# A change to a kernel

A Trainium2 kernel in raw Bass. Each change is traced through the code before it is run; then its result is given, and at the end why.

## The inputs

The reference program's inputs, by name, type and shape:

~~~text
x: float32 [8, 1024, 512]
ctx_1024: float32 [8, 1024, 512]
g_xattn: float32 [1]
g_ffn: float32 [1]
L0_xattn_w_q: float32 [512, 512]
L0_xattn_w_k: float32 [512, 512]
L0_xattn_w_v: float32 [512, 512]
L0_ffn_W1: float32 [2048, 512]
L0_ffn_b1: float32 [2048]
L0_ffn_W2: float32 [512, 2048]
L0_ffn_b2: float32 [512]
~~~

## The kernel

This version passes the check below. Parts that the changes do not touch are left out, as marked.

~~~python
from contextlib import ExitStack
import math
import concourse.bass as bass
from concourse import mybir
ALU = mybir.AluOpType
ACT = mybir.ActivationFunctionType
AX = mybir.AxisListType
F32 = mybir.dt.float32
F16 = mybir.dt.float16
I32 = mybir.dt.int32
P = 128
HI, LO = 0, 1
PASSES = ((HI, HI), (LO, HI), (HI, LO))
def gated_block(nc, x, ctxT, g_xattn, g_ffn, wqT, wkT, wv, w1T, b1c, w2T, b2, out):
    B, _, NQ, DC, QS = ctxT.shape
    S = NQ * QS
    N, D = x.shape
    FC = b1c.shape[1]
    NT = N // P
    TB = S // P
# ... lines 21 to 38 left out
    with es:
# ... lines 40 to 45 left out
        a_s = sb("a_s", [P, 2, DC, D], F16)
        wv_s = sb("wv_s", [P, 2, DC, D], F16)
        raw = sb("raw", [P, DC * S])
        ctx_s = sb("ctx_s", [P, 2, 2, DC, S], F16)
        tT = sb("tT", [P, 2, 2, DC, 2 * P], F16)
        v_s = sb("v_s", [P, 2, 2, TB, D], F16)
        xnT = sb("xnT", [P, 2, 2, DC, 2 * P], F16)
# ... lines 53 to 56 left out
        p32 = sb("p32", [P, S])
        p_s = sb("p_s", [P, 2, 2, S], F16)
        pT = sb("pT", [P, 2, 2, TB, P], F16)
        w1_s = sb("w1_s", [P, DC, FC * P], F16)
        v_work = sb("v_work", [P, 8192], F16)
        vr = sb("vr", [P, 3, D // 2])
        WR = 2
# ... lines 64 to 70 left out
        ones = sb("ones", [P, P])
# ... lines 72 to 83 left out
        cmax = sb("cmax", [P, NQ + 1])
# ... lines 85 to 91 left out
        wqk_in = ctx_s[:, 1, :, :, :].rearrange("p a c s -> p (a c s)").bitcast(F32) \
            .rearrange("p (w c d) -> p w c d", w=2, c=DC)
        prod_in = v_s[:, 1, :, :, :].rearrange("p a t d -> p (a t d)").bitcast(F32) \
            .rearrange("p (w c d) -> p w c d", w=2, c=DC)
        wv32 = prod_in[:, 0]
        raw_q = raw[:, :].rearrange("p (q c s) -> p q c s", q=NQ, c=DC)
# ... lines 98 to 101 left out
        w2_s = raw[:, :].bitcast(F16).rearrange("p (f d) -> p f d", d=D)
        x2_in = v_work[:, :].bitcast(F32).rearrange("p (t d) -> p t d", d=D)
        yT = [ctx_s[:, g].rearrange("p a c s -> p (a c s)")[:, 0:14 * 4 * P]
# ... lines 105 to 123 left out
        s_ps = ps("s_ps", [P, S])
        e_ps = ps("e_ps", [P, S])
        v_ps = ps("v_ps", [P, D])
# ... lines 127 to 130 left out
        vp_a, vp_b, vp_c = e_ps[:, 0:D // 2], v_ps[:, 0:D // 2], e_ps[:, D:D + D // 2]
        vp_b0 = e_ps[:, D + D // 2:2 * D]
        bank_a, bank_b, bank_c = [v_ps[:, :], o_ps[:, :]], m_ps[:, :], t_ps[:, :, :].rearrange("p a n -> p (a n)")
        x_in = [sem(f"x_in{i}") for i in range(8)]
        ctx_in = [sem(f"ctx_in{q}") for q in range(NQ)]
        w_qk_in = [sem(f"w_qk_in{c}") for c in range(DC)]
# ... lines 137 to 144 left out
        ctx_max, ctx_col, ctx_diag = sem("ctx_max"), sem("ctx_col"), sem("ctx_diag")
# ... lines 146 to 184 left out
        wmx = col(C_ALLW + 2, 2 * DC).rearrange("p (w c) -> p w c", w=2)
        wmp, wbound = col(C_ALLW + 2 + 2 * DC, DC), col(C_ALLW + 2 + 3 * DC)
# ... lines 187 to 193 left out
        PLAIN = 2
        NP = (NT - PLAIN * TB) // 2
        SPLIT_AT, PRE_AT, MAIN_AT, LAST_AT = (TB * (PLAIN - 1) + n for n in (4, 5, 6, 7))
        FIRST_SPLITS = {5: (0,), 6: (1, 2), 7: (3,)}
        def pair(t, at):
            u, odd = divmod(t - at, 2)
            return u if not odd and 0 <= u < NP else None
        def ctx_landed(batch, q):
            return 16 * (batch + 1 - q % 2)
        def pair_at(u):
            b, q = PLAIN + u // NQ, u % NQ
            return b, q, b % 2
        def nth_of(u, n):
            return 3 * u + n
        V11, V22, V21 = 1, 2, 3
        B12_DONE, BD_DONE, B21_DONE = 1, 2, 3
        EARLY_MAX = {2: (1, 0), 3: (1, 2)}
        MAX_AT = {2: (1, (1,)), 3: (1, (3,)), 8: (2, (0, 1)), 10: (2, (2,)), 11: (2, (3,))}
        for b in range(PLAIN + 1, B):
            for q, at in enumerate((-3, -1, 1, 3)):
                MAX_AT[TB * (b - 1) + at] = (b, (q,))
        SCALE_AT = {TB * (b - 1) + 4: b for b in range(1, B)}
        W_PLAN = {**{t: "S" for t in range(TB, 2 * TB)}, **{t: "S" for t in range(2 * TB + 1, 3 * TB + 1)},
                  **{t: "T" for t in (29, 30, 32, 37, 38, 40, 45, 46, 53, 54, 55, 56)}}
        TOTAL_SLOTS = {2 * TB: 0, 3 * TB + 1: 1}
        W_LATE = 4
        LATE_UNIT = {0: (0, 1), 1: (2,), 2: (3,)}
        def w_late_at(j):
            return (p32[:, :], p_s[:, 0].rearrange("p a s -> p (a s)").bitcast(F32),
                    p_s[:, 1].rearrange("p a s -> p (a s)").bitcast(F32))[j % 3]
        W_CHUNKS = [(src, dst, k) for src, dst in ((w1T, w1_s), (w2T, w2_s)) for k in range(DC * FC * P // WCH)]
        W_FIRST = NQ * (B - 1 - PLAIN)
        NW = len(W_CHUNKS)
        W_STEPS = []
        for at, kinds in W_PLAN.items():
            for kind in kinds:
                W_STEPS.append((at, kind, sum(k == kind for _, k, _ in W_STEPS)))
        def w_turn(t, kind):
            return [(m, n) for m, (at, k, n) in enumerate(W_STEPS) if at == t and k == kind]
        def w_dst(n):
            _, dst, k = W_CHUNKS[n]
# ... lines 235 to 240 stand in the diff
            return it * (BODY // 2) * 32 + (s // 2 + 2) * 32
        def turned_before(it, s):
            return it * BODY * 16 + 16 * ((s + LN_LEAD) - (s + LN_LEAD) % 2)
        NU, UG = NG * 4, 4
        ORDER = (0, 2, 1, 3)
        TILE = (0, 2, 1, 3)
        FIRST_Y = NT - 7
        B22, B11, B21, T1, T2, T3, T4 = range(7)
        def rows_at(q):
            n = 0 if q < 2 else 3 if q == 2 else 1 + q % 2
            return rows8[n], rows7[n]
        def x2_at(g, i):
            return x_ring[:, 4 + i] if g % 3 == 2 else x2_in[:, (i, (6, 4, 7, 5)[i])[g % 3]]
        X2_SPARE = ctx_s[:, 0].rearrange("p a c s -> p (a c s)")[:, 14 * 4 * P:16 * 4 * P].bitcast(F32)
        def x2_first(e):
            g, i = e // GT, TILE[e % GT]
            if g:
                return x2_at(g, i)
            return (X2_SPARE, g32[:, 1], x_ring[:, 0], x_ring[:, 1])[e]
        def rows_step(g):
            return 0 if g == 1 else 4 * g - 5
        EARLY = 6
        ROWS_Q0 = {rows_step(g): g for g in range(2, NG)}
        ROWS_Q1 = {0: 1, **{rows_step(g) + 1: g for g in range(2, NG)}}
        BIAS = {2: 0, 4: 1, **{rows_step(g) + 2: g for g in range(2, NG)}}
        def t_bank(s):
            if s == -1:
                return o_ps[:, :].rearrange("p (a n) -> p a n", a=2)
            if s == 0:
                return e_ps[:, 0:D].rearrange("p (a n) -> p a n", a=2)
            return t_ps[:, :, :]
        def o_bank(last, s):
            return e_ps[:, 0:D] if last and s == BODY else o_ps[:, :]
        def v_diagonal(par, a, q):
            return v_s[:, par, a, 2 * q:2 * q + 2].rearrange("p t (h n) -> p (t h) n", h=2)[:, 0:4:3]
        block = es.enter_context(nc.Block())
        @block.sync
        def _(sp):
            def load_x(tile):
                sp.dma_start(x_ring[:, tile], x_tiles[tile]).then_inc(x_in[tile], 16)
            for c in range(DC):
                sp.dma_start(wqk_in[:, 0, c], wqT[:, c]).then_inc(w_qk_in[c], 16)
                if c == 0:
                    load_x(0)
            for t in range(2, 4):
                load_x(t)
            def load_ctx(batch, q):
# ... lines 288 to 290 left out
                sp.dma_start(raw_q[:, q], ctx_batches[batch][:, q]).then_inc(ctx_in[q], 16)
            def load_weights(m):
                if m >= WR:
                    _, kind, n = W_STEPS[m - WR]
                    sp.wait_ge(w_summed if kind == "S" else w_ternary, n + 1)
                src, _, k = W_CHUNKS[W_STEPS[m][2]]
                sp.dma_start(w_in[:, m % WR], src[:, k * WCH:(k + 1) * WCH]).then_inc(w_loaded[m % WR], 16)
            def load_late(j):
# ... lines 299 to 306 left out
                src, _, k = W_CHUNKS[n]
# ... lines 308 to 326 left out
            def turn_row(it, s, last=False):
                t = it * BODY + s
                k = t + XT_LEAD
                if s + XT_LEAD >= 4:
                    sp.wait_ge(t_mm, k - 2)
                    sp.sem_inc(turn_free, 1)
                pr, q = ((s + XT_LEAD) // 2) % 2, (s + XT_LEAD) % 2
                turn(k, s % 2, xnT[:, pr, :, :, q * P:(q + 1) * P])
# ... lines 335 to 346 left out
            def slot(it, s, last=False):
                t = it * BODY + s
                if t > 1 and (not last or t + XT_LEAD < NT):
                    turn_row(it, s, last)
                if not last or t + 6 < NT:
                    sp.wait_ge(x2_stored[(s + 6) % 8], it * (BODY // 8) * 16 + ((s - 2) // 8 + 2) * 16)
                    sp.dma_start(x_ring[:, (s + 6) % 8], x_tiles[t + 6]).then_inc(x_in[(s + 6) % 8], 16)
                u = pair(t, PRE_AT)
                if u is not None and u + NQ < NP:
                    load_ctx(PLAIN + 1 + u // NQ, u % NQ)
                if last and t == NT - 8:
                    sp.wait_ge(s_mm, NT - TB)
                    for i in range(8):
                        sp.wait_ge(x2_stored[i], 2 * 16)
                    load_first(0)
                if last and t in (NT - 7, NT - 6, NT - 5):
                    load_first(t - NT + 8)
                if last and t == NT - 4:
                    sp.wait_ge(sums_split, NP)
                    load_second(0)
                    load_second(2)
                if last and t == NT - 3:
                    sp.wait_ge(vp_mm[3], NP)
                    load_second(1)
                    load_second(3)
                if last and t in (FIRST_Y + 3, FIRST_Y + 5):
                    turn_y((t - FIRST_Y - 3) // 2)
                if not last or t < NT:
                    turn_p(it, s)
                for m, (at, _, _) in enumerate(W_STEPS):
                    if at == t + 1:
                        load_weights(m)
                sp.wait_ge(o_done, t + O0)
                sp.dma_start(out_tiles[t - 1], x_ring[:, (s - 1) % 8]).then_inc(x2_stored[(s - 1) % 8], 16)
                if t == 1:
                    for q in range(NQ):
                        load_ctx(1, q)
                for q in FIRST_SPLITS.get(t - 1, ()):
                    load_ctx(2, q)
            for i in range(8):
                sp.sem_inc(x2_stored[i], 16)
            for r in range(2):
                sp.sem_inc(p_turned[r], 32)
            sp.sem_inc(pv_mm, PV0)
            sp.sem_inc(o_done, O0)
            sp.sem_inc(y_done, GT)
            turn_row(0, -4)
            turn_row(0, -3)
# ... lines 395 to 404 stand in the diff
                for s in range(1, BODY + 1):
                    slot(it, s)
            for s in range(1, BODY + 1):
                slot(TURNS - 1, s, last=True)
            for i in range(8):
                sp.wait_ge(x2_stored[i], 16 * (NT // 8 + 1))
            load_group(2)
            for j in range(3):
                load_late(j)
            for g in range(NG):
                if g and g + 2 < NG:
                    sp.wait_ge(y_done, (g + 1) * GT)
                    load_group(g + 2)
                if g + 1 < NG:
                    if g:
                        sp.wait_ge(h_mm[4], g * UG)
                    else:
                        sp.wait_ge(s_mm, NT)
                    turn_y(2 * g + 2)
                    if g == 0:
                        load_late(3)
                    turn_y(2 * g + 3)
                for i in range(GT):
                    sp.wait_ge(y_done, (g + 1) * GT + i + 1)
                    sp.dma_start(out_tiles[g * GT + i], y_out[:, i]).then_inc(y_stored[i], 16)
            for i in range(4):
                sp.wait_ge(y_stored[i], X2_ALL + 16 * NG)
        @block.gpsimd
        def _(pool):
            g = nc.gpsimd
            g.memset(ones[:, :], 1.0).then_inc(consts, 1)
            g.dma_start(b1_s[:, :], b1c).then_inc(b1_in, 16)
            g.dma_start(col(C_G0), g_xattn.partition_broadcast(P)).then_inc(small_in, 16)
            g.dma_start(col(C_G1), g_ffn.partition_broadcast(P)).then_inc(small_in, 16)
            g.memset(minus_half[:, :], -0.5).then_inc(consts, 1)
            g.memset(cmax[:, :], TINY).then_inc(consts, 1)
            g.memset(ident[:, :], 0.0).then_inc(consts, 1)
            g.memset(causal[:, :], 0.0).then_inc(consts, 1)
            pool.wait_ge(consts, 5)
            g.affine_select(out=ident[:, :], in_=ident[:, :], compare_op=ALU.not_equal, fill=1.0, base=0,
                            pattern=[[-1, P]], channel_multiplier=1).then_inc(consts, 1)
            g.affine_select(out=causal[:, :], in_=causal[:, :], compare_op=ALU.is_ge, fill=NEG, base=0,
# ... lines 447 to 456 left out
            def weight_parts():
                b11, b12 = wv32[:, 0:2, 0:D // 2], wv32[:, 0:2, D // 2:D]
                b21, b22 = wv32[:, 2:4, 0:D // 2], wv32[:, 2:4, D // 2:D]
                pool.wait_ge(w_v_in, 16 * DC)
# ... lines 461 to 466 left out
            def ctx_parts(u):
                b, q, _ = pair_at(u)
                a11, a12 = raw_q[:, q, 0:2, 0:P], raw_q[:, q, 2:4, 0:P]
                a21, a22 = raw_q[:, q, 0:2, P:2 * P], raw_q[:, q, 2:4, P:2 * P]
                pool.wait_ge(ctx_in[q], ctx_landed(b, q))
# ... lines 472 to 564 left out
        def _(act):
            a = nc.scalar
            for c in range(DC):
# ... lines 568 to 570 left out
            for c in range(DC):
                act.dma_start(wv32[:, c], wv[:, c]).then_inc(w_v_in, 16)
            def ctx_upper(batch, par, q):
                act.wait_ge(ctx_scaled, batch + 1)
                cols = slice(q * 2 * P, (q + 1) * 2 * P)
                a.activation(ctx_s[:, par, HI, :, cols], raw_q[:, q], ACT.Copy,
                             scale=csc[:, :]).then_inc(ctx_hi, 1)
# ... lines 578 to 600 left out
            def v12_upper(u):
                _, q, par = pair_at(u)
                act.wait_ge(vp_mm[3], u + 1)
                a.activation(v_s[:, par, HI, 2 * q, D // 2:D], vp_a, ACT.Copy, scale=V_DOWN).then_inc(vb_hi, 1)
            def vd_upper(u):
                _, q, par = pair_at(u)
# ... lines 607 to 609 left out
            def v21_upper(u):
                _, q, par = pair_at(u)
                act.wait_ge(vb_sum, nth_of(u, V21))
                a.activation(v_s[:, par, HI, 2 * q + 1, 0:D // 2], vr[:, 2], ACT.Copy, scale=V_DOWN).then_inc(vb_hi, 1)
            def softmax(it, s):
# ... lines 615 to 619 left out
                a.activation(p32[:, 0:w], s_ps[:, 0:w], ACT.Exp, bias=ebias[:, r:r + 1],
                             scale=esc[:, (s // TB) % 2:(s // TB) % 2 + 1],
                             accum_out=rowsum[:, r:r + 1]).then_inc(p_exp, 1)
# ... lines 623 to 625 left out
            def sum_weight(m, n):
                act.wait_ge(w_loaded[m % WR], 16 * (m // WR + 1))
                a.activation(w_junk(n), w_in[:, m % WR], ACT.Abs, accum_out=wsum[:, n:n + 1]).then_inc(w_summed, 1)
# ... lines 629 to 639 left out
            def v_upper(it, s):
                j, par = (s + 1) % TB, ((s + 1) // TB) % 2
                act.wait_ge(v_mm, it * BODY + s + 2)
                a.activation(v_s[:, par, HI, j], v_ps[:, :], ACT.Copy, scale=V_DOWN).then_inc(v_hi, 1)
            def slot(it, s, last=False):
# ... lines 645 to 658 left out
                    v_first(pre)
                if tail is not None:
                    v21_upper(tail)
                if not last or t + LN_LEAD < NT:
                    rows_upper(it, s)
                for q in FIRST_SPLITS.get(t, ()):
                    ctx_upper(1, 1, q)
                if t == 4:
                    weight_parts_upper()
                if t + 1 < PLAIN * TB:
                    v_upper(it, s)
                if t == 1:
                    ctx_upper(0, 0, 3)
                if pre == 0:
                    v_first(pre)
                if main is not None:
                    v12_upper(main)
                    vd_upper(main)
                if split is not None:
                    b, q, par = pair_at(split)
                    ctx_upper(b, par, q)
                for m, n in w_turn(t, "S"):
                    sum_weight(m, n)
                if last and t in (FIRST_Y + 2, FIRST_Y + 4):
                    y_upper((t - FIRST_Y) // 2 - 1)
            def unit_copy(U):
                act.wait_ge(h_mm[1], U + 1)
                a.activation(rr[:, R1], bank_a[U % 2], ACT.Copy).then_inc(r1_out, 1)
            def y_upper(q):
                r8, r7 = rows_at(q)
                act.wait_ge(y_comb, 4 * q + 4)
                if q == 1:
                    act.wait_ge(y_turned[0], 16)
                if q == 2:
                    for i in range(2):
                        act.wait_ge(x_turned[i], 16 * NT)
                if q >= 4:
                    act.wait_ge(y_turned[q % 2], 16 * (q // 2))
                a.activation(r7[:, HI].rearrange("p o n -> p (o n)"), r8[:, 1:8].rearrange("p o n -> p (o n)"),
                             ACT.Copy).then_inc(y_hi, 1)
            def wv_bound():
                act.wait_ge(w_v_in, 16 * DC)
# ... lines 701 to 708 stand in the diff
            rows_upper(0, -4)
            wv_bound()
            act.wait_ge(a_scaled, 1)
            for m in range(DC):
                act.wait_ge(a_mm, m + 1)
                a.activation(a_s[:, HI, m], a_ps[m], ACT.Copy, scale=col(C_SA)).then_inc(a_hi, 1)
                if m == 1:
                    rows_upper(0, -3)
            ctx_bound(0)
            rows_upper(0, -2)
# ... lines 719 to 729 stand in the diff
            slot(0, 0)
            ctx_upper(0, 0, 2)
            for it in range(TURNS - 1):
                for s in range(1, BODY + 1):
                    slot(it, s)
            for s in range(1, BODY + 1):
                slot(TURNS - 1, s, last=True)
            def gelu(U, n, j, half, src):
                f = U % UG * 4 + j
                a.activation(g32n[:, j, half * 2 * P:(half + 1) * 2 * P], src, ACT.Gelu, bias=b1_s[:, f:f + 1],
                             scale=1.0 / YN).then_inc(g_act, 1)
            def upper(U, n, needs):
                j = ORDER[n]
                act.wait_ge(g_act, 8 * U + needs)
                a.activation(g_s[:, U % 2, j, HI], g32n[:, j], ACT.Copy, scale=col(C_SG)).then_inc(g_hi, 1)
            def halves(src, p):
                return src[:, p * 2 * P:(p + 1) * 2 * P]
            def unit_top(U):
                if U == 0:
                    act.wait_ge(h_mm[6], U + 1)
                    a.activation(rr[:, R2], bank_a[U % 2], ACT.Copy).then_inc(r2_out, 1)
                act.wait_ge(c11_sum, U + 1)
                if U:
                    act.wait_ge(g_split, 4 * U - 2)
                for p in range(2):
                    gelu(U, p, 2 * p, 0, halves(rr[:, R1], p))
                if U:
                    act.wait_ge(h_mm[6], U + 1)
                    a.activation(rr[:, R2], bank_a[U % 2], ACT.Copy).then_inc(r2_out, 1)
                act.wait_ge(c12_sum, U + 1)
                for p in range(2):
                    gelu(U, 2 + p, 2 * p, 1, halves(rr[:, R2], p))
                upper(U, 0, 3)
                act.wait_ge(h_mm[7], U + 1)
                a.activation(rr[:, R3], bank_a[U % 2], ACT.Copy).then_inc(r3_out, 1)
                upper(U, 1, 4)
            def unit_end(U):
                act.wait_ge(c22_sum, U + 1)
                if U:
                    act.wait_ge(g_split, 4 * U)
                for p in range(2):
                    gelu(U, 4 + p, 2 * p + 1, 1, halves(rr[:, R3], p))
# ... lines 772 to 791 left out
        def _(dve):
            v = nc.vector
            links = [0]
            def linked(ins):
                links[0] += 1
                ins.then_inc(link, 1)
                dve.wait_ge(link, links[0])
            def power_scale(mx, pw, scale, top):
                linked(v.tensor_scalar(mx, mx, TINY, None, ALU.max))
                linked(v.tensor_scalar(pw.bitcast(I32), mx.bitcast(I32), 0x7F800000, None, ALU.bitwise_and))
                linked(v.reciprocal(scale, pw))
                linked(v.tensor_scalar(scale, scale, top, None, ALU.mult))
            def ctx_lower(batch, par, q):
                dve.wait_ge(ctx_hi, 4 * batch + q + 1)
                cols = slice(q * 2 * P, (q + 1) * 2 * P)
                v.scalar_tensor_tensor(out=ctx_s[:, par, LO, :, cols], in0=raw_q[:, q], scalar=csc[:, :],
                                       in1=ctx_s[:, par, HI, :, cols], op0=ALU.mult,
                                       op1=ALU.subtract).then_inc(ctx_split, 1)
            def weights_max(c):
                dve.wait_ge(w_qk_in[c], 32)
                v.tensor_reduce(wmx[:, :, c], wqk_in[:, :, c], AX.X, ALU.max,
                                apply_absolute_value=True).then_inc(wqk_max, 1)
            def bound_product():
                dve.wait_ge(wqk_max, DC)
                linked(v.tensor_tensor(wmp[:, :], wmx[:, 0], wmx[:, 1], ALU.mult))
                v.tensor_reduce(wbound[:, :], wmp[:, :], AX.X, ALU.add).then_inc(a_bound, 1)
            def scale_product():
                dve.wait_ge(a_bound_all, 1)
                linked(v.tensor_copy(col(C_MA), BOUND))
                power_scale(col(C_MA), col(C_PA), col(C_SA), TOP)
                v.tensor_scalar(col(C_EA), col(C_PA), 1.0 / (XN * T_DOWN * TOP * TOP_V * math.sqrt(D)), None,
                                ALU.mult).then_inc(a_scaled, 1)
            def product_lower():
                for m in range(DC):
                    dve.wait_ge(a_hi, m + 1)
                    v.scalar_tensor_tensor(out=a_s[:, LO, m], in0=a_ps[m], scalar=col(C_SA), in1=a_s[:, HI, m],
                                           op0=ALU.mult, op1=ALU.subtract).then_inc(a_split, 1)
            def wv_max():
                dve.wait_ge(b1_in, 16)
                v.tensor_reduce(col(C_BMAX), b1_s[:, :], AX.X, ALU.max, apply_absolute_value=True).then_inc(wmax, 1)
                dve.wait_ge(wmax, 2)
                for w in range(2):
                    v.tensor_scalar(dg[:, w], ident[:, :], col(C_WMAX + w), None, ALU.mult).then_inc(w_diag, 1)
            def scale_wv():
                dve.wait_ge(wmax_all, 1)
                linked(v.tensor_reduce(col(C_ALLW, 2), MAXES.rearrange("p (w n) -> p w n", w=2), AX.X, ALU.max))
                linked(v.tensor_scalar(col(C_ALLW + 1), col(C_ALLW + 1), float(D), None, ALU.add))
                power_scale(col(C_ALLW, 2), col(C_PW, 2), col(C_SW, 2), TOP_V)
                v.tensor_scalar(col(C_SG), col(C_SG), G_TOP / TOP_V, None, ALU.mult).then_inc(wv_scaled, 1)
            def gates():
                dve.wait_ge(tanh_done, 1)
                linked(v.tensor_scalar(col(C_FW), col(C_PW), col(C_TANH0), 1.0 / (P_UP * V_DOWN * TOP_V * TOP_V),
                                       ALU.mult, ALU.mult))
                linked(v.tensor_scalar(col(C_FG), col(C_PG), col(C_TANH1), 1.0 / G_TOP, ALU.mult, ALU.mult))
                dve.wait_ge(b2_in, 16)
                linked(v.tensor_scalar(b2_row[:, :], b2_row[:, :], col(C_TANH1), None, ALU.mult))
                linked(v.tensor_scalar(fsc[:, 0:1], col(C_FW), col(C_CP), None, ALU.mult))
            def wv_lower():
                dve.wait_ge(wv_hi, 1)
                v.scalar_tensor_tensor(out=wv_s[:, LO], in0=wv32, scalar=col(C_SW), in1=wv_s[:, HI],
                                       op0=ALU.mult, op1=ALU.subtract).then_inc(wv_split, 1)
            def ctx_quarter(batch, q):
# ... lines 854 to 859 stand in the diff
                v.scalar_tensor_tensor(out=wvt[:, LO, k].rearrange("p k c n -> p (k c n)"),
                                       in0=wvt32[:, k].rearrange("p k c n -> p (k c n)"), scalar=col(C_SW),
                                       in1=wvt[:, HI, k].rearrange("p k c n -> p (k c n)"), op0=ALU.mult,
                                       op1=ALU.subtract).then_inc(wvt_split, 1)
            def ctx_parts_lower(u):
                dve.wait_ge(sums_hi, u + 1)
                v.scalar_tensor_tensor(out=ctx_sums[:, LO].rearrange("p k c n -> p (k c n)"),
                                       in0=sums32[:, :].rearrange("p k c n -> p (k c n)"), scalar=csc[:, :],
                                       in1=ctx_sums[:, HI].rearrange("p k c n -> p (k c n)"), op0=ALU.mult,
                                       op1=ALU.subtract).then_inc(sums_split, 1)
            def v11(u):
                dve.wait_ge(vp_mm[2], u + 1)
                dve.wait_ge(vr_out, nth_of(u, 1))
                v.tensor_tensor(vr[:, 0], vr[:, 0], vp_b if u else vp_b0, ALU.add).then_inc(vb_sum, 1)
            def v22(u):
                dve.wait_ge(vp_mm[7], u + 1)
                dve.wait_ge(vr_out, nth_of(u, 3))
                v.tensor_tensor(vr[:, 1], vr[:, 1], vp_c, ALU.add).then_inc(vb_sum, 1)
            def v21(u):
                dve.wait_ge(vp_mm[4], u + 1)
                dve.wait_ge(vr_out, nth_of(u, 2))
                v.tensor_tensor(vr[:, 2], vr[:, 2], vp_c, ALU.add).then_inc(vb_sum, 1)
            def v12_lower(u):
                _, q, par = pair_at(u)
                dve.wait_ge(vb_hi, nth_of(u, B12_DONE))
                v.scalar_tensor_tensor(out=v_s[:, par, LO, 2 * q, D // 2:D], in0=vp_a, scalar=V_DOWN,
                                       in1=v_s[:, par, HI, 2 * q, D // 2:D], op0=ALU.mult,
                                       op1=ALU.subtract).then_inc(vb_split, 1)
            def vd_lower(u):
                _, q, par = pair_at(u)
                dve.wait_ge(vb_hi, nth_of(u, BD_DONE))
                v.scalar_tensor_tensor(out=v_diagonal(par, LO, q), in0=vr[:, 0:2], scalar=V_DOWN,
                                       in1=v_diagonal(par, HI, q), op0=ALU.mult,
                                       op1=ALU.subtract).then_inc(vb_split, 1)
            def v21_lower(u):
                _, q, par = pair_at(u)
                dve.wait_ge(vb_hi, nth_of(u, B21_DONE))
                v.scalar_tensor_tensor(out=v_s[:, par, LO, 2 * q + 1, 0:D // 2], in0=vr[:, 2], scalar=V_DOWN,
                                       in1=v_s[:, par, HI, 2 * q + 1, 0:D // 2], op0=ALU.mult,
                                       op1=ALU.subtract).then_inc(vb_split, 1)
            def ctx_diagonal(batch):
                dve.wait_ge(ctx_max, batch + 1)
                v.tensor_reduce(ccol[:, :], cmax[:, :], AX.X, ALU.max).then_inc(ctx_col, 1)
                dve.wait_ge(ctx_col, batch + 1)
                v.tensor_scalar(dg[:, 0], ident[:, :], ccol[:, :], None, ALU.mult).then_inc(ctx_diag, 1)
            def scale_first_ctx():
                dve.wait_ge(ctx_max_all, 1)
                linked(v.tensor_reduce(col(C_CM), MAXES[:, 0:P], AX.X, ALU.max))
                power_scale(col(C_CM), col(C_CP), col(C_CR), TOP_V)
                v.tensor_copy(csc[:, :], col(C_CR)).then_inc(ctx_scaled, 1)
                linked(v.tensor_scalar(esc[:, 0:1], col(C_EA), col(C_CP), None, ALU.mult))
# ... lines 911 to 920 left out
            def ctx_scale(batch, par, nth):
                dve.wait_ge(ctx_max_all, batch + 1)
                def after(ins, n):
                    ins.then_inc(link, 1)
                    dve.wait_ge(link, nth * 4 + links[0] + n)
                after(v.tensor_reduce(col(C_CM), MAXES[:, 0:P], AX.X, ALU.max), 1)
# ... lines 927 to 933 left out
            def t_lower(it, s):
                pr, h = ((s + T_LEAD) // 2) % 2, s % 2
                dve.wait_ge(t_hi, it * BODY + s + T_LEAD + 1)
                v.scalar_tensor_tensor(out=tT[:, pr, LO, 2 * h:2 * h + 2], in0=t_bank(s), scalar=T_DOWN,
                                       in1=tT[:, pr, HI, 2 * h:2 * h + 2], op0=ALU.mult,
                                       op1=ALU.subtract).then_inc(t_split, 1)
            def v_lower(it, s):
                j, par = (s + 1) % TB, ((s + 1) // TB) % 2
                dve.wait_ge(v_hi, it * BODY + s + 2)
                v.scalar_tensor_tensor(out=v_s[:, par, LO, j], in0=v_ps[:, :], scalar=V_DOWN,
                                       in1=v_s[:, par, HI, j], op0=ALU.mult,
                                       op1=ALU.subtract).then_inc(v_split, 1)
            def first_stats(k):
                dve.wait_ge(x_in[k], 16)
                if k >= 2:
                    dve.wait_ge(xn_ready, k - 1)
                v.bn_stats(bn6[:, k % 2], x_ring[:, k]).then_inc(bn_done, 1)
                dve.wait_ge(bn_done, k + 1)
                ln_variance(k, k % 2)
            def first_rows(k):
                ln_rows(k, k % 2, x_ring[:, k], False)
            def slot(it, s, last=False):
# ... lines 956 to 963 left out
                if live:
# ... lines 965 to 968 left out
                    v.tensor_reduce(negmax[:, r:r + 1], s_ps[:, 0:(i + 1) * P], AX.X, ALU.max,
# ... lines 970 to 990 left out
                if not last or t < NT - T_LEAD:
                    t_lower(it, s)
# ... lines 993 to 1041 left out
                if t in MAX_AT:
                    batch, quarters = MAX_AT[t]
                    for q in quarters:
                        ins = ctx_quarter(batch, q)
                    if quarters[-1] == NQ - 1:
                        ins.then_inc(ctx_max, 1)
# ... lines 1048 to 1057 left out
                if t in TOTAL_SLOTS:
                    w = TOTAL_SLOTS[t]
                    dve.wait_ge(w_summed, (w + 1) * NW // 2)
                    v.tensor_reduce(wtot[:, w:w + 1], wsum[:, w * NW // 2:(w + 1) * NW // 2], AX.X,
# ... lines 1062 to 1129 left out
                                           in1=x2_at(g, i), op0=ALU.mult,
                                           op1=ALU.add).then_inc(y_done, 1)
            def thresholds():
                dve.wait_ge(w_total_all, 2)
                for w, (th, nth) in enumerate(((C_TH1, C_NTH1), (C_TH2, C_NTH2))):
                    v.tensor_scalar(col(th), TOTALS[:, w:w + 1], 0.5 / (D * FC * P), 0.5e-8, ALU.mult,
                                    ALU.max).then_inc(w_thresh, 1)
                    dve.wait_ge(w_thresh, 2 * w + 1)
                    v.tensor_scalar(col(nth), col(th), -1.0, None, ALU.mult).then_inc(w_thresh, 1)
                dve.wait_ge(w_thresh, 4)
            def ternary(m, n, src, loaded, count):
                w = n // (NW // 2)
                th, nth = ((C_TH1, C_NTH1), (C_TH2, C_NTH2))[w]
                if n == 0:
                    thresholds()
                dve.wait_ge(loaded, count)
                if n:
                    dve.wait_ge(w_ternary, n)
                if w:
                    dve.wait_ge(sums_made, 4 * (W_FIRST + (n - NW // 2) // 2 + 1))
                neg = w_neg[:, :]
                if n == NW - W_LATE - 1:
                    neg = w_in[:, (m + 1) % WR].bitcast(F16)[:, 0:WCH]
                if n >= NW - W_LATE:
                    neg = pT[:, 0, 0].rearrange("p j n -> p (j n)")
                v.tensor_scalar(neg, src, col(nth), None, ALU.is_lt).then_inc(w_negs, 1)
                v.tensor_scalar(w_dst(n), src, col(th), None, ALU.is_gt).then_inc(w_negs, 1)
                dve.wait_ge(w_negs, 2 * n + 2)
                v.tensor_tensor(w_dst(n), w_dst(n), neg, ALU.subtract).then_inc(w_ternary, 1)
            weights_max(0)
            first_stats(0)
            weights_max(1)
            first_rows(0)
            first_stats(1)
            weights_max(2)
            first_rows(1)
            weights_max(3)
            bound_product()
            first_stats(2)
            scale_product()
            first_stats(3)
            dve.wait_ge(consts, 7)
# ... lines 1172 to 1183 stand in the diff
            dve.wait_ge(xn_ready, 5)
            slot(0, 0)
            for it in range(TURNS - 1):
                for s in range(1, BODY + 1):
                    slot(it, s)
            for s in range(1, BODY + 1):
                slot(TURNS - 1, s, last=True)
            lower(0, 1)
            for U in range(NU):
                q0, q1 = ROWS_Q0.get(U), ROWS_Q1.get(U)
                if U and U % UG == 0:
                    finish_rows(U // UG - 1)
                if U + 1 < NU:
                    unit_copy(U + 1)
                    unit_first(U + 1)
                lower(U, 2)
                lower(U, 3)
                if q0 is not None:
                    y_stats(q0 * GT)
                if q1 is not None:
                    y_stats(q1 * GT + 2)
                if U + 1 < NU:
                    unit_second(U + 1)
                if q0 is not None:
                    y_stats(q0 * GT + 1)
                if q1 is not None:
                    y_stats(q1 * GT + 3)
                if U + 1 < NU:
                    lower(U + 1, 0)
                if q0 is not None:
                    y_normal(q0 * GT)
                if q1 is not None:
                    y_normal(q1 * GT + 2)
                if U + 1 < NU:
                    lower(U + 1, 1)
                if q0 is not None:
                    y_normal(q0 * GT + 1)
                if q1 is not None:
                    y_normal(q1 * GT + 3)
                if U - 1 in ROWS_Q0:
                    y_lower(2 * ROWS_Q0[U - 1])
                if U - 1 in ROWS_Q1:
# ... lines 1226 to 1230 left out
        def _(pe):
            mm = nc.tensor.matmul
            def product(m, cs):
                for c in cs:
                    pe.wait_ge(w_qk_in[c], 32)
                    last_mm = mm(a_ps[m], wqk_in[:, 0, c, m * P:(m + 1) * P], wqk_in[:, 1, c, :],
                                 start=(c == 0), stop=(c == DC - 1))
                return last_mm
            def unit_product(U, k, first):
                g, bank = U // UG, (bank_a[U % 2], bank_b, bank_c)[(0, 0, 1, 2, 0, 2, 0, 0)[k]]
                row = (None, B11, B21, B22, T4, T1, T2, T3)[k]
                for p in range(2):
                    m = U % UG * 2 + p
                    for a in (HI, LO):
                        for c in range(2):
                            w = (None, w1v[:, 0, c, m, 0], w1v[:, 1, c, m, 0], wS[3][:, c, m], w1v[:, 1, c, m, 1],
                                 wS[0][:, c, m], wS[1][:, c, m], wS[2][:, c, m])[k]
                            last_mm = mm(bank[:, p * 2 * P:(p + 1) * 2 * P], w, yT[g % 2][:, a, row, c, :],
# ... lines 1249 to 1283 left out
            def back(U, n):
# ... lines 1285 to 1289 left out
                for i in range(GT):
# ... lines 1291 to 1294 left out
                    for a in (HI, LO):
                        last_mm = mm(y_ps[i], g_s[:, U % 2, j, a, i * P:(i + 1) * P], w2_s[:, f, :],
# ... lines 1297 to 1300 left out
            def spread_ctx(batch):
                pe.wait_ge(ctx_diag, batch + 1)
                mm(MAXES[:, 0:P], ones[:, :], dg[:, 0], start=True, stop=True).then_inc(ctx_max_all, 1)
            def v_part(u, k):
                b, q, par = pair_at(u)
                def block(i, h):
                    j = 2 * q + i
                    return lambda a, c: ctx_s[:, par, a, 2 * h + c, j * P:(j + 1) * P]
                def part(n):
# ... lines 1310 to 1314 left out
                left, right, bank, first = {
                    1: (block(0, 0), weight(0, 0), vp_a, True),
                    6: (part(1), weight_part(1), vp_a, False),
                    5: (part(0), weight_part(0), vp_a, False),
                    3: (part(3), weight(1, 1), vp_a, False),
                    2: (block(0, 1), weight(1, 0), vp_b if u else vp_b0, True),
                    7: (part(2), weight_part(2), vp_c, True),
                    4: (block(1, 1), weight_part(3), vp_c, False)}[k]
                for n, (ca, va) in enumerate(PASSES):
                    for c in range(2):
                        last_mm = mm(bank, left(ca, c), right(va, c), start=(first and n == 0 and c == 0),
# ... lines 1326 to 1354 left out
            def t_product(it, s):
# ... lines 1356 to 1361 left out
                for dd in range(2):
                    d = 2 * h + dd
                    for n, (xa, aa) in enumerate(PASSES):
                        for c in range(DC):
# ... lines 1366 to 1369 left out
                            last_mm = mm(bank[:, dd], a_s[:, aa, c, d * P:(d + 1) * P], xnT[:, pr, xa, c, :],
                                         start=(n == 0 and c == 0), stop=(n == 2 and c == DC - 1))
                last_mm.then_inc(t_mm, 1)
            def v_product(it, s):
                j, par = (s + 1) % TB, ((s + 1) // TB) % 2
                if s >= 0:
                    pe.wait_ge(ctx_split, it * 8 + (s + 1) // TB * 4 + j // 2 + 1)
                    pe.wait_ge(v_split, it * BODY + s + 1)
                for n, (ca, va) in enumerate(PASSES if s >= 0 else ((HI, HI), (HI, LO), (LO, HI))):
                    if s < 0 and n == 0:
                        pe.wait_ge(wv_hi, 1)
                        pe.wait_ge(ctx_hi, 1)
                    if s < 0 and va == LO:
                        pe.wait_ge(wv_split, 1)
                    if s < 0 and ca == LO:
                        pe.wait_ge(ctx_split, 1)
                    for c in range(DC):
                        last_mm = mm(v_ps[:, :], ctx_s[:, par, ca, c, j * P:(j + 1) * P], wv_s[:, va, c, :],
                                     start=(n == 0 and c == 0), stop=(n == 2 and c == DC - 1))
                last_mm.then_inc(v_mm, 1)
            def slot(it, s, last=False):
# ... lines 1391 to 1395 left out
                if not last or t < NT:
# ... lines 1397 to 1402 left out
                    for lo in range(0, w, 512):
                        hi = min(w, lo + 512)
                        for n, (ta, ca) in enumerate(PASSES):
                            for c in range(DC):
                                last_mm = mm(s_ps[:, lo:hi], tT[:, pr, ta, c, q * P:(q + 1) * P],
                                             ctx_s[:, par, ca, c, lo:hi], start=(n == 0 and c == 0),
                                             stop=(n == 2 and c == DC - 1))
# ... lines 1410 to 1420 left out
                if t == PRE_AT:
                    v_product(it, s)
# ... lines 1423 to 1425 left out
                    unit_second(0)
                    unit_third(0)
                if last and t == NT - 1:
                    unit_first(0)
                if t + 1 < PLAIN * TB and t != PRE_AT:
                    v_product(it, s)
                if t - 1 in TOTAL_SLOTS:
                    w = TOTAL_SLOTS[t - 1]
                    pe.wait_ge(w_total, w + 1)
                    mm(TOTALS[:, w:w + 1], ones[:, :], wtot[:, w:w + 1], start=True, stop=True).then_inc(w_total_all, 1)
                if s >= 1:
                    pe.wait_ge(p_turned[(s - 1) % 2], p_turned_by(it, s - 1))
                    if t <= PLAIN * TB:
                        pe.wait_ge(v_split, t)
                    else:
                        u = (t - 1 - PLAIN * TB) // 2
                        pe.wait_ge(vb_split, nth_of(u, B12_DONE))
                        pe.wait_ge(vb_split, nth_of(u, BD_DONE))
                        if (t - 1) % 2:
                            pe.wait_ge(vb_split, nth_of(u, B21_DONE))
                    if not last or t < NT:
                        pe.wait_ge(o_done, t + O0 - 1)
                    jn, par = (s - 1) % TB, ((s - 1) // TB) % 2
                    for n, (pa, va) in enumerate(PASSES):
                        for j in range(jn + 1):
                            last_mm = mm(o_bank(last, s), pT[:, (s - 1) % 2, pa, j], v_s[:, par, va, j],
                                         start=(n == 0 and j == 0), stop=(n == 2 and j == jn))
                    last_mm.then_inc(pv_mm, 1)
            pe.wait_ge(consts, 1)
            for _ in range(WARM):
                mm(m_ps[:, 0:P], ones[:, :], ones[:, :], start=True, stop=True)
            for c in range(2):
                for m in range(DC):
                    product(m, (c,))
            for m in range(DC):
                product(m, (2, 3)).then_inc(a_mm, 1)
                if m == 0:
                    pe.wait_ge(a_bound, 1)
                    mm(BOUND, ones[:, :], wbound[:, :], start=True, stop=True).then_inc(a_bound_all, 1)
            pe.wait_ge(w_diag, 2)
            mm(MAXES, ones[:, :], dg[:, :, :].rearrange("p w n -> p (w n)"), start=True,
               stop=True).then_inc(wmax_all, 1)
# ... lines 1468 to 1475 stand in the diff
                    slot(it, s)
            for s in range(1, BODY + 1):
                slot(TURNS - 1, s, last=True)
            unit_last(0)
            for U in range(NU):
                more = U + 1 < NU
                if more:
                    unit_first(U + 1)
                back(U, 0)
                if more:
                    unit_second(U + 1)
                back(U, 1)
                if more:
                    unit_third(U + 1)
                back(U, 2)
                if more:
                    unit_last(U + 1)
                back(U, 3)
def kernel(x, ctx_1024, g_xattn, g_ffn, L0_xattn_w_q, L0_xattn_w_k, L0_xattn_w_v, L0_ffn_W1, L0_ffn_b1,
           L0_ffn_W2, L0_ffn_b2):
    import numpy as np
    import concourse.bacc as bacc
    from concourse.bass_utils import run_bass_kernel_spmd
    B, S, D = x.shape
    C = D // P
    def chunks(a):
        return np.ascontiguousarray(a.reshape(a.shape[0] // P, P, -1).transpose(1, 0, 2))
    arrays = {
        "x": np.ascontiguousarray(np.asarray(x).reshape(B * S, D)),
        "ctxT": np.ascontiguousarray(np.asarray(ctx_1024).transpose(0, 2, 1).reshape(B, C, P, 4, S // 4)
                                     .transpose(0, 2, 3, 1, 4)),
        "g_xattn": np.asarray(g_xattn),
        "g_ffn": np.asarray(g_ffn),
        "wqT": chunks(np.asarray(L0_xattn_w_q).T),
        "wkT": chunks(np.asarray(L0_xattn_w_k).T),
        "wv": chunks(np.asarray(L0_xattn_w_v)),
        "w1T": chunks(np.asarray(L0_ffn_W1).T).reshape(P, -1),
        "b1c": np.ascontiguousarray(np.asarray(L0_ffn_b1).reshape(-1, P).T),
        "w2T": chunks(np.asarray(L0_ffn_W2).T).reshape(P, -1),
        "b2": np.asarray(L0_ffn_b2),
    }
    nc = bacc.Bacc("TRN2", target_bir_lowering=False, num_devices=1)
    args = {n: nc.dram_tensor(f"in_{n}", a.shape, mybir.dt.from_np(a.dtype), kind="ExternalInput").ap()
            for n, a in arrays.items()}
    out = nc.dram_tensor("out_y", (B * S, D), F32, kind="ExternalOutput").ap()
    gated_block(nc, *args.values(), out)
    r = run_bass_kernel_spmd(nc, [{f"in_{n}": a for n, a in arrays.items()}], core_ids=[0])
    return r.results[0]["out_y"].reshape(B, S, D)
~~~

## The check

Each version is built for the chip and then run in the instruction-level simulator with its race detector on. The run must end, and the outputs must be finite and agree with the reference within bounds. A version can fail by a data race, a semaphore race, a deadlock, NaN or inf, wrong values, a read of memory that it has not written, or a refusal by the build. The simulator fills memory that was never written with NaN and refuses most reads of bytes that still belong to an earlier tile.

## Change 1, to the kernel above

~~~diff
--- before.py
+++ after.py
@@ -235,6 +235,7 @@
             return dst[:, :, :].rearrange("p a n -> p (a n)")[:, k * WCH:(k + 1) * WCH]
         def w_junk(n):
             return w1_s[:, :].rearrange("p a n -> p (a n)")[:, n % (NW // 2) * WCH:(n % (NW // 2) + 1) * WCH]
+        FILL = 8
         PV0 = 2
         O0 = 1
         def p_turned_by(it, s):
@@ -395,10 +396,12 @@
             for h in range(2):
                 sp.dma_start(raw[:, h * 2 * S:(h + 1) * 2 * S],
                              ctx_batches[0][:, 2 * h:2 * h + 2].rearrange("p q c s -> p (q c s)")).then_inc(ctx_in[2 * h], 16)
-            for t in range(4, 7):
-                load_x(t)
-            for s in range(-2, 1):
-                turn_row(0, s)
+            load_x(4)
+            turn_row(0, -2)
+            turn_row(0, -1)
+            load_x(5)
+            load_x(6)
+            turn_row(0, 0)
             turn_p(0, 0)
             turn_row(0, 1)
             for it in range(TURNS - 1):
@@ -701,8 +704,9 @@
                 a.activation(wv_s[:, HI], wv32, ACT.Abs, accum_out=col(C_WMAX)).then_inc(wmax, 1)
             def ctx_bound(h):
                 act.wait_ge(ctx_in[2 * h], 16)
-                ins = a.activation(ctx_s[:, 0, HI].rearrange("p c s -> p (c s)")[:, h * DC * S // 2:(h + 1) * DC * S // 2],
-                                   raw[:, h * DC * S // 2:(h + 1) * DC * S // 2], ACT.Abs, accum_out=cmax[:, h:h + 1])
+                part = slice(h * DC * S // 2, (2 + h) * DC * S // 4)
+                ins = a.activation(ctx_s[:, 0, HI].rearrange("p c s -> p (c s)")[:, part],
+                                   raw[:, part], ACT.Abs, accum_out=cmax[:, h:h + 1])
                 if h:
                     ins.then_inc(ctx_max, 1)
             rows_upper(0, -5)
@@ -719,11 +723,11 @@
             ctx_bound(1)
             act.wait_ge(wv_scaled, 1)
             a.activation(wv_s[:, HI], wv32, ACT.Copy, scale=col(C_SW)).then_inc(wv_hi, 1)
+            ctx_upper(0, 0, 0)
             t_upper(0, -2)
             t_upper(0, -1)
             act.wait_ge(small_in, 32)
             a.activation(col(C_TANH0, 2), col(C_G0, 2), ACT.Tanh).then_inc(tanh_done, 1)
-            ctx_upper(0, 0, 0)
             ctx_upper(0, 0, 1)
             v_upper(0, -1)
             rows_upper(0, -1)
@@ -854,6 +858,10 @@
                 dve.wait_ge(ctx_in[q], ctx_landed(batch, q))
                 return v.tensor_reduce(cmax[:, q:q + 1], raw[:, q * DC * QS:(q + 1) * DC * QS], AX.X, ALU.max,
                                        apply_absolute_value=True)
+            def first_ctx_max():
+                dve.wait_ge(ctx_in[2], 16)
+                linked(v.tensor_reduce(cmax[:, 2:3], raw[:, 3 * DC * S // 4:DC * S], AX.X, ALU.max,
+                                       apply_absolute_value=True))
             def weight_parts_lower(h):
                 dve.wait_ge(wvt_hi, 1)
                 k = slice(2 * h, 2 * h + 2)
@@ -1172,12 +1180,13 @@
             wv_max()
             product_lower()
             scale_wv()
+            first_ctx_max()
             ctx_diagonal(0)
-            t_lower(0, -2)
             scale_first_ctx()
-            first_stats(4)
             wv_lower()
             ctx_lower(0, 0, 0)
+            first_stats(4)
+            t_lower(0, -2)
             t_lower(0, -1)
             v_lower(0, -1)
             ctx_lower(0, 0, 1)
@@ -1468,8 +1477,10 @@
             t_product(0, -2)
             t_product(0, -1)
             spread_ctx(0)
+            for _ in range(FILL):
+                mm(v_ps[:, 0:P], ones[:, :], ones[:, :], start=True, stop=True)
+            v_product(0, -1)
             t_product(0, 0)
-            v_product(0, -1)
             slot(0, 0)
             for it in range(TURNS - 1):
                 for s in range(1, BODY + 1):
~~~

### Trace

1. Hunks in order.
 - Constant `FILL = 8`.
 - SP preamble: `load_x(5)` and `load_x(6)` move behind `turn_row(0, -2)` and `turn_row(0, -1)` (`x_ring`, `x_in[5]`, `x_in[6]`, the `turn` DMAs).
 - `ctx_bound`: new slice `part` of `raw` and of the junk area `ctx_s[:, 0, HI]`.
 - ACT preamble: `ctx_upper(0, 0, 0)` moves before the two `t_upper` calls (`ctx_scaled`, `ctx_hi`, `t_hi`).
 - DVE: new `first_ctx_max` (`ctx_in[2]`, `raw`, `cmax[:, 2:3]`, `link`).
 - DVE preamble: that call added; `t_lower(0, -2)` and `first_stats(4)` move behind `ctx_lower(0, 0, 0)`.
 - PE: 8 matmuls into `v_ps[:, 0:P]`; `v_product(0, -1)` goes before `t_product(0, 0)`.

2. SP order. `turn_row(0, -4)` is the first turn and uses `k = t + XT_LEAD`; with XT_LEAD = 4 it is row 0, so -2 and -1 are rows 2 and 3, and 0 is row 4. The wait `t_mm >= k - 2` applies only for `s + XT_LEAD >= 4`, first at s = 0 with value 2. Could the later `load_x(5)` starve something that row 2 or 3 needs? `rows_upper(0, -5)` being the first, row 3 is `rows_upper(0, -2)`, which ACT issues after `ctx_bound(0)`; that waits `ctx_in[0] >= 16`, whose DMA is issued before these turns. DVE's preamble reads x rows only to `first_stats(4)`, and `load_x(4)` still precedes the turns. Rows 5 and 6 are first wanted by the slots. `load_x` has no wait, and each tile has its own `x_in`. The body of `turn` is left out, but the turns keep their mutual order. No cycle here.

3. Coverage of the maximum. With S = 1024 and DC = 4, `raw` has 4096 columns. h = 0 gives slice(0, 2048); h = 1 gives slice(2048, 3·4096/4 = 3072). `first_ctx_max` takes 3072 to 4096. The three pieces cover everything once. The DMA with h = 1 fills `raw[:, 2*S:4*S]`, 2048 to 4096, and increments `ctx_in[2]`; both ACT h = 1 and DVE wait `ctx_in[2]` for 16. Input and output of the activation use the same `part`, so the shapes agree. The junk no longer fills the last quarter of `ctx_s[:, 0, HI]`; is that quarter read before being written? `ctx_upper(0, 0, q)` for q = 0..3 writes all columns as real data, and `ctx_lower` waits `ctx_hi` for its own q. Not read early.

4. `cmax`. Column 2 is within the NQ + 1 = 5 columns. Its earlier writer is Pool's `g.memset(cmax[:, :], TINY).then_inc(consts, 1)`; DVE has done `dve.wait_ge(consts, 7)` before the new call. The following `ctx_diagonal(0)` reduces all of `cmax` on the same engine. The Trainium skill's VectorE page warns that a same-engine read after write is unsafe without a semaphore; `linked` increments `link` on the reduce and waits for it, so the read is ordered. Columns 0 and 1 remain covered by `ctx_max`, which ACT's second bound increments. Does batch 1 inherit a stale column 2? `MAX_AT` has batch 1 quarters 1 and 3 and `EARLY_MAX` has 0 and 2; the consumer of `EARLY_MAX` is left out. Were column 2 stale, the scale would come from a larger maximum, which cannot overflow anything.

5. The extra `link` count. `linked` raises `links[0]` and the semaphore together, so each later wait moves up by one. `ctx_scale` uses `nth * 4 + links[0] + n`, which reads the same Python counter. A hard-coded `link` value elsewhere would break, but none stands in the printed lines. The operand form (fp32 SBUF reduce with `apply_absolute_value`) is the one of `ctx_quarter`, and its output is one column per partition.

6. Is there a cycle among ACT, DVE and PE? ACT now does `ctx_upper(0, 0, 0)`, waiting `ctx_scaled >= 1`, before `t_upper(0, -2)`. `ctx_scaled` comes from DVE's `scale_first_ctx`, which waits `ctx_max_all >= 1`, from PE's `spread_ctx(0)`, which follows `t_product(0, -2)` and `t_product(0, -1)`. If `t_product(0, -1)` waited for the evacuation of the first product, a deadlock would follow, as both `t_upper` and `t_lower(0, -2)` now come later. The banks: `t_bank(-2)` is `t_ps`, `t_bank(-1)` is `o_ps`, `t_bank(0)` is `e_ps`. All three differ, so no evacuation is needed for these products. The head of `t_product` is left out; nothing printed shows such a wait, and the separate banks remove its purpose.

7. Continue the chain. `spread_ctx(0)` waits `ctx_diag >= 1`, from `ctx_diagonal(0)`, which waits `ctx_max >= 1`, from ACT's `ctx_bound(1)`, ahead of the moved call. Next DVE: `scale_first_ctx`, then `wv_lower` waiting `wv_hi` (ACT, just before `ctx_upper(0, 0, 0)`), then `ctx_lower(0, 0, 0)` waiting `ctx_hi >= 1`. Then `first_stats(4)`: `x_in[4]` and `xn_ready >= 3`, rows 0 to 2 only. Then `t_lower(0, -2)` waiting `t_hi >= 0 - 2 + 2 + 1 = 1`, which ACT gives after its moved call. Row 4 is used by `rows_upper(0, -1)`, after `v_upper(0, -1)`; nothing before it on DVE or ACT needs row 4. The later `dve.wait_ge(xn_ready, 5)` still follows the stats. No cycle.

8. PE order. `v_product(0, -1)` waits `wv_hi`, `ctx_hi`, `wv_split`, `ctx_split`, each for 1. All come from step 7's chain without `t_product(0, 0)`. Then `v_mm` = 1 frees `v_upper(0, -1)` (wait 0 - 1 + 2 = 1) and `v_lower`. `t_product(0, 0)` makes `t_mm` = 3, wanted by `turn_row(0, 1)` (k = 5, value 3), placed after `turn_p(0, 0)`. `turn_row(0, 0)` wants 2, already given. The `ctx_split` count is incremented by DVE in the same order 0, 1, so the threshold 1 means quarter 0.

9. The fill matmuls. `ones` is written by Pool and `pe.wait_ge(consts, 1)` precedes; the form is that of the WARM loop, 128 fp32 columns in one bank. Is `v_ps` being read then? Its first named reader is `v_upper(0, -1)`, after `v_mm`. `a_ps` is defined in left-out lines and may alias it. Its readers are ACT (`a_hi`) and DVE `product_lower`. DVE reaches `ctx_diagonal(0)` after `product_lower`, and `ctx_diag` is what PE awaits in `spread_ctx(0)`, ahead of the fills. Moreover `scale_wv`'s reads are earlier on DVE too, and `product_lower` waited `a_hi` up to 4, so ACT's reads are finished. The DVE reads need completion: the earlier `t_product(0, -2)` reads `a_s` LO for every c, which is the output of those same instructions.

10. Could `MAXES` lie in `v_ps`, so that the fills wipe it before `scale_first_ctx` reads it? Its definition is left out. `spread_ctx` recurs for later batches while `v_ps` holds V products and `vp_b`; such sharing would collide there, so a bank apart is indicated. Afterwards `v_product` begins with `start=True`, which per the PSUM page of the Trainium skill clears the bits and overwrites, so the fills leave no residue. PE writes land in issue order, as that page states, so fill followed by product is ordered.

11. Weighing. The maximum is fully covered, the link count moves consistently, and the reordered waits form no printed cycle. The riskiest new access is the fill into `v_ps`, closed by `pe.wait_ge(ctx_diag, batch + 1)` together with the `a_s` LO reads of `t_product(0, -2)`. The remaining doubt is a hidden wait in `t_product(0, -1)`, made unlikely by `t_bank`. A pass is forecast.

Verdict before the run: it passes the check (chance of passing: 88 in 100).

### Result

The version passed the check. It also gave the right result on a Trainium2 chip.

## Why change 1 passed

A near version failed with a data race:

~~~text
RaceCondition: Single-core race (core 0)
READ(cmax) without proper synchronization with prior op WRITE(cmax) which is DVE instruction #41, but this READ is only synchronized with DVE instructions through #39.
Prior Instruction I-6143 : DVE TensorReduce wait:S[ctx_in2]>=16 out=[dt.float32@cmax_set+2:[[5, 128], [1, 1]]] in=[dt.float32@raw_set+3072:[[4096, 128], [1, 1024]]] op=AluOpType.max axis=AxisListType.X apply_absolute_value=True 
Current Instruction I-6145 : DVE TensorReduce wait:S[ctx_max]>=1 out=[dt.float32@ccol_set:[[1, 128], [1, 1]]] in=[dt.float32@cmax_set:[[5, 128], [1, 5]]] op=AluOpType.max axis=AxisListType.X  update:S[ctx_col]++1
~~~

From that version to this one:

~~~diff
--- before.py
+++ after.py
@@ -861,5 +861,6 @@
             def first_ctx_max():
                 dve.wait_ge(ctx_in[2], 16)
-                v.tensor_reduce(cmax[:, 2:3], raw[:, 3 * DC * S // 4:DC * S], AX.X, ALU.max, apply_absolute_value=True)
+                linked(v.tensor_reduce(cmax[:, 2:3], raw[:, 3 * DC * S // 4:DC * S], AX.X, ALU.max,
+                                       apply_absolute_value=True))
             def weight_parts_lower(h):
                 dve.wait_ge(wvt_hi, 1)
~~~

The easiest place to break was the new maximum on DVE. `ctx_bound(1)` now stops at column 3072 of `raw`, and `first_ctx_max` reduces columns 3072 to 4096 into `cmax[:, 2:3]`. The next DVE call, `ctx_diagonal(0)`, reduces all five columns of `cmax`.

Its printed wait, `dve.wait_ge(ctx_max, batch + 1)`, covers the increment that `ctx_bound(1)` makes on ACT. It says nothing of the write that DVE itself has just issued. `linked(...)` closes this: the reduce increments `link`, and `dve.wait_ge(link, links[0])` holds the queue until it has completed.

The near version issued the same reduce bare. Its message names the pair: I-6143 writes `cmax_set+2` with no update listed, and I-6145 reads `cmax_set` over `[1, 5]` after waiting only for `S[ctx_max]>=1`. DVE was synchronized only through #39, while the write is #41.

The deciding rule, that program order on one engine does not order a read after a write, is stated by the Trainium skill's VectorE page, and the message reports it broken. The new order on PE and ACT also closed: the run ended without a race or deadlock.

The trace in hindsight. The forecast was right. Step 4 decided it: it named the read after write on `cmax` and closed it with `linked`, which is the one difference from the failing near version. The bounds that step 3 gives for the new reduce (3072 to 4096) agree with the message's `raw_set+3072` and 1024 elements.

Step 4 is false in "Were column 2 stale, the scale would come from a larger maximum": a stale value left in place of the new one could also be smaller. Its claim about overflow therefore does not follow.

Steps 2, 6, 9 and 10 rested partly on left-out lines: the value of XT_LEAD, the head of `t_product`, the definitions of `a_ps` and `MAXES`. The passing run settles the doubts about a hidden wait and a shared bank for this build.

To carry over. When a partial maximum moves onto the Vector engine that next reduces the whole buffer, check that a semaphore wait or an explicit drain covers that write; a wait on an increment that another engine makes without having waited for the write, as ACT's of `ctx_max` here, does not cover it.
